# Three-layer compressed interaction network over gathered embeddings with a dense top

A Trainium2 kernel in raw Bass, and a series of changes to it. Each change is traced through the code, then its result is given.

Embedding rows are gathered and stored to `x_rows`, then reloaded per block of 8 samples into `x_pairs` and `x_rep`. The vector engine forms pairwise products, the scalar engine writes their float32r heads, the vector engine writes the remainders as tails, and the tensor engine accumulates both against weights that were split the same way into head and tail halves. Weights arrive in 16 chunks (0 and 1 for layer 0, 2 to 8 for layer 1, 9 to 15 for layer 2); each is loaded into the tail half of `weights`, split by `split_heads` and finished by `split_tails` in turns named by `split_after`. Step `i` runs layer 0 of block `i`, layer 1 of block `i - 1` and layer 2 of block `i - 2`, with `turn` transposing results for the next layer and reducing folded ones for `z_t`. Counting semaphores such as `products_made`, `heads_made`, `tails_made`, `groups_used`, `weight_heads` and `weight_tails` order the engines.

## The inputs

The reference program's inputs, by name, type and shape:

~~~text
dense_ctx: float32 [512, 16]
ids: int32 [512, 40]
tbl_0: float32 [12500, 32]
tbl_1: float32 [1000, 32]
tbl_2: float32 [1250, 32]
tbl_3: float32 [1250, 32]
tbl_4: float32 [12500, 32]
tbl_5: float32 [1000, 32]
tbl_6: float32 [12500, 32]
tbl_7: float32 [1250, 32]
tbl_8: float32 [125000, 32]
tbl_9: float32 [1250, 32]
tbl_10: float32 [1250, 32]
tbl_11: float32 [12500, 32]
tbl_12: float32 [1250, 32]
tbl_13: float32 [12500, 32]
tbl_14: float32 [1250, 32]
tbl_15: float32 [125000, 32]
tbl_16: float32 [125000, 32]
tbl_17: float32 [125000, 32]
tbl_18: float32 [1250, 32]
tbl_19: float32 [12500, 32]
tbl_20: float32 [12500, 32]
tbl_21: float32 [12500, 32]
tbl_22: float32 [125000, 32]
tbl_23: float32 [12500, 32]
tbl_24: float32 [1000, 32]
tbl_25: float32 [12500, 32]
tbl_26: float32 [1250, 32]
tbl_27: float32 [1000, 32]
tbl_28: float32 [12500, 32]
tbl_29: float32 [1250, 32]
tbl_30: float32 [1250, 32]
tbl_31: float32 [12500, 32]
tbl_32: float32 [1250, 32]
tbl_33: float32 [12500, 32]
tbl_34: float32 [125000, 32]
tbl_35: float32 [1000, 32]
tbl_36: float32 [1250, 32]
tbl_37: float32 [12500, 32]
tbl_38: float32 [1250, 32]
tbl_39: float32 [1250, 32]
W_top1: float32 [416, 512]
b_top1: float32 [512]
W_top2: float32 [512, 256]
b_top2: float32 [256]
W_top3: float32 [256, 1]
L0_rec_W0: float32 [200, 1600]
L0_rec_b0: float32 [200]
L0_rec_W1: float32 [200, 4000]
L0_rec_b1: float32 [200]
L0_rec_W2: float32 [200, 4000]
L0_rec_b2: float32 [200]
~~~

## The kernel

This version passes the check below.

~~~python
from collections import namedtuple
from contextlib import ExitStack
import numpy as np
import concourse.bass as bass
from concourse import mybir
F32 = mybir.dt.float32
F32R = mybir.dt.float32r
I32 = mybir.dt.int32
ALU = mybir.AluOpType
ACT = mybir.ActivationFunctionType
FIELDS = 40
DIM = 32
LAYER = 200
HALF = LAYER // 2
DENSE = 16
TOP1, TOP2 = 512, 256
COLS = 256
BLOCK = COLS // DIM
CG = COLS // 128
DIM_HALF = DIM // CG
FLD_PART = 128 // (CG * BLOCK)
FLD_DMA = FIELDS // FLD_PART
SHIFTS = 3
TILES0 = (FIELDS // 2 + 1) // SHIFTS
PAIRS0 = SHIFTS * FIELDS
REPEATED = -(-(SHIFTS * TILES0 - 1) // FLD_PART)
ROWS_X = FIELDS + REPEATED * FLD_PART
HID_IN, FLD_IN = 25, 5
HID_OUT, FLD_OUT = HALF // HID_IN, FIELDS // FLD_IN
HID_MAIN = HID_IN - 1
MAIN = HID_MAIN * FLD_IN
PAIRS = HID_IN * FLD_IN
TILES = HID_OUT * FLD_OUT
GROUP = 4
FLD_HALVES = FLD_OUT // GROUP
GROUPS = TILES // GROUP
GROUPS0 = 2
TILE_BASE = (0, TILES0, TILES0 + TILES)
ALL_TILES = TILES0 + 2 * TILES
OPERAND_ROWS = (PAIRS0 + 1, PAIRS + 1, PAIRS + 1)
PRODUCT_RING, HEADS_RING = 6, 4
RING = 12
PREP_TILES = 5
EARLY_LOADS, AHEAD_LOADS = 5, 3
FIRST = 4
Q_PARTS = 4
Place = namedtuple("Place", "group ring slot parity")
def cin_kernel(nc, ids, table, w0a, w0b, w1, w2, dense_t, wt1z, wt1d, wt2, wt3, bt1, bt2,
               ident_in, sum16_in, ones_in, out):
    blocks = ids.shape[1] - 1
    batch = blocks * BLOCK
    duos = blocks // 2
    assert blocks >= 6
    last_groups = GROUPS0 + 2 * GROUPS
    def place(layer, block, odd=None):
        if odd is None:
            i = block + layer
            group = slot = 0
            for k in range(i):
                for lay, n in ((0, GROUPS0), (1, GROUPS), (2, GROUPS)):
                    if 0 <= k - lay < blocks:
                        group, slot = group + n, slot + 1
            for lay, n in ((0, GROUPS0), (1, GROUPS))[:layer]:
                if 0 <= i - lay < blocks:
                    group, slot = group + n, slot + 1
            return Place(group, group % RING, slot, slot % 2)
        at = place(layer, 4 + odd)
        return Place(block * last_groups + (at.group - (4 + odd) * last_groups), at.ring,
                     block * 3 + (at.slot - (4 + odd) * 3), at.parity)
    total_groups = blocks * last_groups
    total_slots = blocks * 3
    ctx = ExitStack()
    with ctx:
        def sb(name, shape, dt=F32):
            return ctx.enter_context(nc.sbuf_tensor(name, shape, dt))
        def ps(name, shape, dt=F32):
            return ctx.enter_context(nc.psum_tensor(name, shape, dt))
        def sem(name):
            return ctx.enter_context(nc.semaphore(name))
        x_rows = nc.dram_tensor("x_rows", [duos, 2 * ROWS_X, COLS], F32, kind="Internal").ap()
        with nc.sbuf_tensor("raw_weights", [128, ALL_TILES, 2 * LAYER], F32) as raw_weights:
            pass
        weights = sb("weights", [128, ALL_TILES, 2 * LAYER], F32R)
        x_pairs = sb("x_pairs", [128, 1 + TILES0, COLS])
        x_rep = sb("x_rep", [128, 2, FLD_OUT, COLS])
        hid_rep = [sb(f"hid_rep{n}", [128, HID_OUT, COLS]) for n in (1, 2)]
        with nc.sbuf_tensor("product", [128, PRODUCT_RING, GROUP, COLS], F32) as product:
            pass
        tails = sb("tails", [128, PRODUCT_RING, GROUP, COLS], F32R)
        heads = sb("heads", [128, HEADS_RING, GROUP, COLS], F32R)
        acc_copy = sb("acc_copy", [128, CG, 2 * LAYER])
        y_relu = sb("y_relu", [128, 2, CG, LAYER])
        y_fold = sb("y_fold", [128, 2, LAYER])
        hid = [sb(f"hid{n}", [HALF, COLS]) for n in (1, 2)]
        z_t = sb("z_t", [HALF + DENSE, Q_PARTS, batch])
        gathered = sb("gathered", [128, FIRST, FLD_DMA, DIM_HALF])
        rows_all = sb("rows_all", [128, blocks + 1, FLD_DMA], I32)
        marker = sb("marker", [1, blocks])
        ident = sb("ident", [128, 128])
        sum16 = sb("sum16", [128, BLOCK])
        wt3_sb = sb("wt3_sb", [128, TOP2 // 128])
        bt1_sb = sb("bt1_sb", [128, TOP1 // 128])
        bt2_sb = sb("bt2_sb", [128, TOP2 // 128])
        wt1z_sb = x_pairs[0:HALF + DENSE, :, :].rearrange("p a c -> p (a c)").rearrange(
            "p (q n) -> p q n", q=Q_PARTS)
        wt2_sb = hid_rep[0][:, :, :]
        top1_act = product[:, :, :, :].rearrange("p a b c -> p (a b c)")[:, 0:TOP1 // 128 * batch].rearrange(
            "p (t n) -> p t n", t=TOP1 // 128)
        top2_act = hid_rep[1][:, :, :].rearrange("p a c -> p (a c)")[:, 0:TOP2 // 128 * batch].rearrange(
            "p (t n) -> p t n", t=TOP2 // 128)
        y_row = acc_copy[0:1, :, :].rearrange("p a c -> p (a c)")[:, 0:batch]
        acc = ps("acc", [128, 2, CG, 512])
        hid_ps = ps("hid_ps", [128, 2, 512])
        z_ps = ps("z_ps", [128, 2, 512])
        ids_loaded = sem("ids_loaded")
        consts_loaded = sem("consts_loaded")
        swapped_loaded = [sem(f"swapped_loaded{n}") for n in range(2)]
        prep_added = sem("prep_added")
        weight_heads = sem("weight_heads")
        weight_tails = sem("weight_tails")
        ones_loaded = sem("ones_loaded")
        hid_ones_loaded = sem("hid_ones_loaded")
        rows_ready = sem("rows_ready")
        x_gathered = sem("x_gathered")
        first_gathered = [sem(f"first_gathered{b}") for b in range(FIRST)]
        x_stored = sem("x_stored")
        first_stored = [sem(f"first_stored{b}") for b in range(FIRST)]
        blocks_stored = sem("blocks_stored")
        pairs_loaded = sem("pairs_loaded")
        x_rep_loaded = [[sem(f"x_rep_loaded{p}{h}") for h in range(FLD_HALVES)] for p in range(2)]
        hid_loaded = [[sem(f"hid_loaded{n}{half}") for half in range(2)] for n in (1, 2)]
        products_made = sem("products_made")
        heads_made = sem("heads_made")
        tails_made = sem("tails_made")
        groups_used = sem("groups_used")
        acc_copied = sem("acc_copied")
        y_summed = sem("y_summed")
        halves_summed = sem("halves_summed")
        y_relued = sem("y_relued")
        y_folded = sem("y_folded")
        y_turned = sem("y_turned")
        z_copied = sem("z_copied")
        hid_copied = [sem("hid_copied1"), sem("hid_copied2")]
        top_loaded = sem("top_loaded")
        top2_loaded = sem("top2_loaded")
        top1_done = sem("top1_done")
        top1_relued = sem("top1_relued")
        top2_done = sem("top2_done")
        top2_relued = sem("top2_relued")
        y_done = sem("y_done")
        y_copied = sem("y_copied")
        out_stored = sem("out_stored")
        PAIR_DMAS = 1 + SHIFTS
        X_REP_DMAS = 1 + GROUP
        HID_PART = HID_OUT // 2
        CONSTS = 6
        GATHERS, STORES = 16 * FLD_DMA, 16 * 2
        prep = [(0, GROUP, w0a[:, 0:GROUP, :]), (GROUP, TILES0 - GROUP, w0a[:, GROUP:TILES0, :])]
        for layer, w in ((1, w1), (2, w2)):
            for t in range(0, TILES, PREP_TILES):
                k = min(PREP_TILES, TILES - t)
                prep.append((TILE_BASE[layer] + t, k, w[:, t:t + k, :]))
        split_until = [2, 2 + -(-TILES // PREP_TILES), len(prep)]
        prep_loaded = [sem(f"prep_loaded{n}") for n in range(len(prep))]
        def split_after(i, layer=None, q=None):
            w1 = list(range(split_until[0], split_until[1]))
            w2 = list(range(split_until[1], split_until[2]))
            if i == "start":
                return list(range(split_until[0])) + w1[:3]
            if (i, layer) == (0, 0):
                return w1[3:4]
            if (i, layer) == (1, 1):
                return (w1[3 + q // 2:4 + q // 2] if q else []) + (w2[q // 2 - 2:q // 2 - 1] if q >= GROUPS // 2 else [])
            if (i, layer) == (2, 1):
                return w2[2 + q // 2:] if q == GROUPS - 2 else w2[2 + q // 2:3 + q // 2]
            return []
        def raw(n):
            t, k, _ = prep[n]
            return raw_weights[:, t:t + k, LAYER:2 * LAYER]
        def swapped(n):
            t, k, _ = prep[n]
            flat = hid_rep[n][:, :, :].rearrange("p a c -> p (a c)")
            return flat[:, 0:k * LAYER].rearrange("p (t o) -> p t o", o=LAYER)
        def slots_of(i, odd):
            slots = [(layer, where(layer, i, odd), i - layer) for layer in range(3)]
            if odd is None:
                before = [(layer, where(layer, i - 1, None), i - 1 - layer) for layer in range(3)]
                before = ([x for x in before if x[1]] or [None])[-1]
            else:
                at = slots[0][1]
                before = (2, Place(at.group - GROUPS, (at.ring - GROUPS) % RING, at.slot - 1, 1 - at.parity), i - 3)
            l0, l1, l2 = (x if x[1] else None for x in slots)
            return before, l0, l1, l2
        def above_zero(engine, semaphore, value):
            if not isinstance(value, int) or value > 0:
                engine.wait_ge(semaphore, value)
        def iterations(engine, step):
            for i in range(4):
                step(i, None)
            with engine.Fori(2, blocks // 2) as pair:
                step(pair * 2, 0)
                step(pair * 2 + 1, 1)
            step(blocks, None)
            step(blocks + 1, None)
        def where(layer, i, odd):
            if odd is None:
                return place(layer, i - layer) if 0 <= i - layer < blocks else None
            return place(layer, i - layer, (odd + layer) % 2)
        def dims(columns, c):
            return columns[:, c * 128:(c + 1) * 128]
        def group_tiles(layer, q):
            return TILES0 - GROUP if (layer, q) == (0, 1) else GROUP
        vector_slots = [place(0, 0).slot, place(1, blocks - 1).slot, place(2, blocks - 1).slot]
        block = ctx.enter_context(nc.Block())
        def stored_parts(b, buffer):
            rows = x_rows.rearrange("d (p r) c -> (d p) r c", p=2)[b, 0:ROWS_X, :]
            rows = rows.rearrange("(k f) (s j) -> (f s) k j", f=FLD_PART, j=DIM_HALF)
            return ((rows[:, 0:FLD_DMA, :], gathered[:, buffer, :, :]),
                    (rows[:, FLD_DMA:FLD_DMA + REPEATED, :], gathered[:, buffer, 0:REPEATED, :]))
        def block_rows(duo, parity, first, n):
            at = (parity % 2) * ROWS_X + first
            return x_rows[parity // 2:duos, :, :][duo, at:at + n, :]
        def hid_parts(n, g):
            parts = []
            for rows, first, maps in ((slice(0, MAIN), 0, HID_MAIN), (slice(MAIN, PAIRS), HID_MAIN, 1)):
                at = g * HID_IN + first
                parts.append((hid_rep[n][rows, g, :],
                              hid[n][at:at + maps, :].unsqueeze(1).to_broadcast([maps, FLD_IN, COLS])))
            return parts
        def pairs_parts(duo, parity):
            parts = [(x_pairs[0:PAIRS0, 0, :],
                      block_rows(duo, parity, 0, FIELDS).unsqueeze(1).to_broadcast([FIELDS, SHIFTS, COLS]))]
            for j in range(SHIFTS):
                rows = block_rows(duo, parity, j, FIELDS)
                parts.append((x_pairs[j:PAIRS0:SHIFTS, 1:1 + TILES0, :],
                              bass.AP(tensor=rows.tensor, offset=rows.offset,
                                      ap=[[COLS, FIELDS], [SHIFTS * COLS, TILES0], [1, COLS]])))
            return parts
        @block.sync
        def _(sp):
            def load_pairs(duo, parity):
                for part in pairs_parts(duo, parity):
                    sp.dma_start(*part).then_inc(pairs_loaded, 16)
            sp.dma_start(rows_all[:, :, :], ids).then_inc(ids_loaded, 16)
            for n in range(2):
                t, k, _ = prep[n]
                sp.dma_start(swapped(n), w0b[:, t:t + k, :]).then_inc(swapped_loaded[n], 16)
            for dst, src in ((ident[:, :], ident_in), (sum16[:, :], sum16_in), (z_t[HALF:HALF + DENSE, 0, :], dense_t),
                             (wt3_sb[:, :], wt3), (bt1_sb[:, :], bt1), (bt2_sb[:, :], bt2)):
                sp.dma_start(dst, src).then_inc(consts_loaded, 16)
            for row in (x_pairs[PAIRS0:PAIRS0 + 1, :, :].rearrange("p a c -> p (a c)"),
                        x_rep[PAIRS:PAIRS + 1, :, :, :].rearrange("p a b c -> p (a b c)")):
                sp.dma_start(row, ones_in[:, 0:row.shape[1]]).then_inc(ones_loaded, 16)
            def load_x_rep(duo, parity, half):
                groups = slice(half * GROUP, (half + 1) * GROUP)
                for g in reversed(range(half * GROUP, (half + 1) * GROUP)):
                    fields = block_rows(duo, parity, g * FLD_IN, FLD_IN)
                    sp.dma_start(x_rep[0:MAIN, parity, g, :],
                                 fields.unsqueeze(0).to_broadcast([HID_MAIN, FLD_IN, COLS])).then_inc(x_rep_loaded[parity][half], 16)
                rows = block_rows(duo, parity, half * GROUP * FLD_IN, FIELDS // FLD_HALVES)
                by_field = bass.AP(tensor=rows.tensor, offset=rows.offset,
                                   ap=[[COLS, FLD_IN], [FLD_IN * COLS, GROUP], [1, COLS]])
                sp.dma_start(x_rep[MAIN:PAIRS, parity, groups, :], by_field).then_inc(x_rep_loaded[parity][half], 16)
            sp.wait_ge(first_gathered[0], GATHERS)
            for part in stored_parts(0, 0)[:CG]:
                sp.dma_start(*part).then_inc(first_stored[0], 16)
            sp.wait_ge(first_stored[0], STORES)
            for part in pairs_parts(0, 0)[2:]:
                sp.dma_start(*part).then_inc(pairs_loaded, 16)
            sp.wait_ge(pairs_loaded, 16 * PAIR_DMAS)
            load_x_rep(0, 0, 0)
            sp.wait_ge(prep_added, 2)
            for n in range(2):
                row = hid_rep[n][PAIRS:PAIRS + 1, :, :].rearrange("p a c -> p (a c)")
                sp.dma_start(row, ones_in[:, 0:row.shape[1]]).then_inc(hid_ones_loaded, 16)
            def load_hid(n, groups=range(HID_OUT)):
                for g in groups:
                    for part in hid_parts(n, g):
                        sp.dma_start(*part).then_inc(hid_loaded[n][g // HID_PART], 16)
            def step(i, odd, duo=None):
                l0, l1, l2 = (where(layer, i, odd) for layer in range(3))
                whole = odd is not None
                parity = odd if whole else i % 2
                duo = duo if whole else i // 2
                if whole or i + 1 < blocks:
                    if whole:
                        sp.wait_ge(hid_copied[0], i + 1)
                    else:
                        sp.wait_ge(products_made, l0.group + GROUPS0)
                    if whole or i + 1 >= FIRST:
                        sp.wait_ge(blocks_stored, i + 1)
                    else:
                        sp.wait_ge(first_stored[i + 1], STORES)
                    load_pairs(duo, 1 + parity)
                if not whole and i == 0:
                    load_x_rep(0, 0, 1)
                if not whole and 0 < i < blocks and l2 is None:
                    for half in range(FLD_HALVES):
                        load_x_rep(duo, parity, half)
                if whole or i < blocks:
                    if not whole:
                        sp.wait_ge(hid_copied[0], i + 1)
                    if l1 is not None:
                        sp.wait_ge(products_made, l1.group + GROUPS)
                    load_hid(0, (0, 2, 3) if not whole and i == 0 else range(HID_OUT))
                    for half in range(FLD_HALVES) if l2 is not None else ():
                        sp.wait_ge(products_made, l2.group + (half + 1) * HID_OUT)
                        load_x_rep(duo, parity, half)
                if l1 is not None:
                    sp.wait_ge(hid_copied[1], i)
                    if l2 is not None:
                        sp.wait_ge(products_made, l2.group + GROUPS)
                    load_hid(1)
            for i in range(4):
                step(i, None)
            with sp.Fori(2, duos - 1) as duo:
                step(duo * 2, 0, duo)
                step(duo * 2 + 1, 1, duo)
            step(blocks - 2, None)
            step(blocks - 1, None)
            sp.wait_ge(products_made, place(0, blocks - 1).group + GROUPS0)
            sp.dma_start(wt1z_sb[0:HALF, :, :], wt1z).then_inc(top_loaded, 16)
            sp.dma_start(wt1z_sb[HALF:HALF + DENSE, 0, :], wt1d).then_inc(top_loaded, 16)
            step(blocks, None)
            sp.wait_ge(products_made, place(1, blocks - 1).group + GROUPS)
            sp.dma_start(wt2_sb, wt2).then_inc(top2_loaded, 16)
            sp.wait_ge(y_copied, 1)
            sp.dma_start(out.rearrange("b o -> o b"), y_row).then_inc(out_stored, 16)
            sp.wait_ge(out_stored, 16)
        @block.gpsimd
        def _(pool):
            def gather(buffer, k, rows, done):
                pool.indirect_dma_start(gathered[:, buffer, k, :], None, table,
                                        bass.IndirectOffsetOnAxis(rows, 0)).then_inc(done, 16)
            def add(s):
                if s in vector_slots:
                    return
                pool.wait_ge(acc_copied, s + 1)
                pool.dma_start(acc_copy[:, :, 0:LAYER], acc_copy[:, :, LAYER:2 * LAYER],
                               accum_op=ALU.add).then_inc(y_summed, 16)
            pool.wait_ge(rows_ready, 1)
            for b in range(FIRST):
                for k in range(FLD_DMA):
                    gather(b, k, rows_all[:, b, k:k + 1], first_gathered[b])
            for b in range(2, FIRST):
                pool.wait_ge(first_gathered[b], GATHERS)
                for part in stored_parts(b, b):
                    pool.dma_start(*part).then_inc(first_stored[b], 16)
            add(0)
            for b in range(1, FIRST):
                pool.wait_ge(first_stored[b], STORES)
            pool.memset(marker[:, 0:1], 0.0).then_inc(blocks_stored, FIRST - 1)
            pool.wait_ge(first_stored[0], STORES)
            for b in range(FIRST, blocks):
                first = 1 + (b - FIRST) * 3
                add(first)
                for k in range(FLD_DMA):
                    gather(0, k, rows_all[:, b, k:k + 1], x_gathered)
                pool.wait_ge(x_gathered, (b - (FIRST - 1)) * GATHERS)
                add(first + 1)
                add(first + 2)
                for part in stored_parts(b, 0):
                    pool.dma_start(*part).then_inc(x_stored, 16)
                pool.wait_ge(x_stored, (b - (FIRST - 1)) * STORES)
                pool.memset(marker[:, b:b + 1], 0.0).then_inc(blocks_stored, 1)
            for s in range(1 + (blocks - FIRST) * 3, total_slots):
                add(s)
        @block.scalar
        def _(act):
            loads = [0]
            def load_weights(until):
                while loads[0] < min(until, len(prep)):
                    n = loads[0]
                    act.dma_start(raw(n), prep[n][2]).then_inc(prep_loaded[n], 16)
                    loads[0] += 1
            def split_heads(*chunks_now):
                for n in chunks_now:
                    t, k, _ = prep[n]
                    if n < 2:
                        act.wait_ge(prep_added, n + 1)
                    else:
                        act.wait_ge(prep_loaded[n], 16)
                    act.activation(weights[:, t:t + k, 0:LAYER], raw(n), ACT.Copy).then_inc(weight_heads, 1)
                    if n >= split_until[1]:
                        load_weights(n + 1 + AHEAD_LOADS)
            load_weights(EARLY_LOADS)
            *before_store, before_pairs, behind_pairs = split_after("start")
            split_heads(*before_store)
            act.wait_ge(first_gathered[0], GATHERS)
            for part in stored_parts(0, 0)[CG:]:
                act.dma_start(*part).then_inc(first_stored[0], 16)
            split_heads(before_pairs)
            act.wait_ge(first_stored[0], STORES)
            for part in pairs_parts(0, 0)[:2]:
                act.dma_start(*part).then_inc(pairs_loaded, 16)
            split_heads(behind_pairs)
            act.wait_ge(first_gathered[1], GATHERS)
            for part in stored_parts(1, 1):
                act.dma_start(*part).then_inc(first_stored[1], 16)
            act.wait_ge(pairs_loaded, 16 * PAIR_DMAS)
            load_weights(split_until[0] + 4)
            def make_heads(layer, at, b, q):
                g, ring = at.group + q, (at.ring + q) % RING
                tiles = group_tiles(layer, q)
                act.wait_ge(products_made, g + 1)
                above_zero(act, groups_used, g - (HEADS_RING - 1))
                rows = OPERAND_ROWS[layer]
                act.activation(heads[0:rows, ring % HEADS_RING, 0:tiles, :], product[0:rows, ring % PRODUCT_RING, 0:tiles, :],
                               ACT.Copy).then_inc(heads_made, 1)
            def copy_acc(layer, at, b):
                act.wait_ge(groups_used, at.group + (GROUPS, GROUPS0)[layer == 0])
                above_zero(act, y_relued, at.slot)
                act.activation(acc_copy[:, :, :], acc[:, at.parity, :, 0:2 * LAYER], ACT.Copy).then_inc(acc_copied, 1)
            def relu(layer, at, b):
                if at.slot in vector_slots if isinstance(at.slot, int) else False:
                    act.wait_ge(halves_summed, vector_slots.index(at.slot) + 1)
                else:
                    act.wait_ge(y_summed, (at.slot - (isinstance(at.slot, int) and at.slot > vector_slots[1])) * 16)
                above_zero(act, y_turned, at.slot - 1)
                act.activation(y_relu[:, at.parity, :, :], acc_copy[:, :, 0:LAYER], ACT.Relu).then_inc(y_relued, 1)
            def copy_turned(layer, at, b):
                act.wait_ge(y_turned, at.slot + 1)
                cols = slice(b * BLOCK, (b + 1) * BLOCK) if isinstance(b, int) else bass.ds(b * BLOCK, BLOCK)
                if layer < 2:
                    for half in range(2):
                        above_zero(act, hid_loaded[layer][half], b * (32 * HID_PART))
                    act.activation(hid[layer][:, :], hid_ps[0:HALF, layer, 0:COLS], ACT.Copy).then_inc(hid_copied[layer], 1)
                    act.activation(z_t[0:HALF, layer, cols], z_ps[0:HALF, at.parity, 0:BLOCK], ACT.Copy).then_inc(z_copied, 1)
                else:
                    act.activation(z_t[0:HALF, 2:4, cols],
                                   z_ps[0:HALF, at.parity, 0:2 * BLOCK].rearrange("p (q b) -> p q b", q=2),
                                   ACT.Copy).then_inc(z_copied, 1)
            def last_heads_and_results(slot, previous):
                for q in range(3):
                    make_heads(*slot, q)
                copy_acc(*previous)
                relu(*previous)
                make_heads(*slot, 3)
                copy_turned(*previous)
                for q in range(4, GROUPS):
                    make_heads(*slot, q)
            def heads_and_results(slot, previous):
                for q in range(4):
                    make_heads(*slot, q)
                copy_acc(*previous)
                make_heads(*slot, 4)
                make_heads(*slot, 5)
                relu(*previous)
                make_heads(*slot, 6)
                make_heads(*slot, 7)
                copy_turned(*previous)
            def step(i, odd):
                before, l0, l1, l2 = slots_of(i, odd)
                first, second = (l1, l2) if l1 else (l2, None)
                if first and not l0:
                    heads_and_results(first, before)
                    if second:
                        last_heads_and_results(second, first)
                    return
                if before and before[0] == 0:
                    copy_acc(*before)
                    relu(*before)
                    copy_turned(*before)
                    act.wait_ge(hid_copied[0], 1)
                    for part in hid_parts(0, 1):
                        act.dma_start(*part).then_inc(hid_loaded[0][0], 16)
                    make_heads(*l0, 0)
                    make_heads(*l0, 1)
                    before = None
                    load_weights(split_until[1])
                elif l0:
                    make_heads(*l0, 0)
                    make_heads(*l0, 1)
                    split_heads(*(split_after(i, 0, 0) if odd is None else ()))
                def split_now(q):
                    return split_after(i, 1, q) if odd is None and l1 else ()
                split_heads(*split_now(0))
                for q in range(2) if first else ():
                    make_heads(*first, q)
                if odd is None and i == 1:
                    load_weights(split_until[1] + AHEAD_LOADS)
                if before:
                    copy_acc(*before)
                split_heads(*split_now(2))
                for q in range(2, 4) if first else ():
                    make_heads(*first, q)
                if before:
                    relu(*before)
                if l0 and first:
                    copy_acc(*l0)
                split_heads(*split_now(4))
                for q in range(4, 6) if first else ():
                    make_heads(*first, q)
                if before and (before[0] < 2 or not l0):
                    copy_turned(*before)
                    before = None
                split_heads(*split_now(6))
                if first:
                    make_heads(*first, 6)
                if l0 and first:
                    relu(*l0)
                if first:
                    make_heads(*first, 7)
                for q in range(2) if second else ():
                    make_heads(*second, q)
                if l0 and before:
                    copy_turned(*before)
                if l0 and first:
                    copy_turned(*l0)
                if second:
                    for q in range(2, 4):
                        make_heads(*second, q)
                    copy_acc(*first)
                    make_heads(*second, 4)
                    make_heads(*second, 5)
                    relu(*first)
                    make_heads(*second, 6)
                    make_heads(*second, 7)
                    copy_turned(*first)
            iterations(act, step)
            step(blocks + 2, None)
            act.wait_ge(consts_loaded, 16 * CONSTS)
            act.wait_ge(groups_used, total_groups)
            for t in range(TOP1 // 128):
                act.wait_ge(top1_done, t + 1)
                act.activation(top1_act[:, t, :], acc[:, t // CG, t % CG, 0:batch], ACT.Relu,
                               bias=bt1_sb[:, t:t + 1]).then_inc(top1_relued, 1)
            for t in range(TOP2 // 128):
                act.wait_ge(top2_done, t + 1)
                act.activation(top2_act[:, t, :], hid_ps[:, t, 0:batch], ACT.Relu,
                               bias=bt2_sb[:, t:t + 1]).then_inc(top2_relued, 1)
            act.wait_ge(y_done, 1)
            act.activation(y_row, z_ps[0:1, 0, 0:batch], ACT.Copy).then_inc(y_copied, 1)
        @block.vector
        def _(dve):
            dve.wait_ge(ids_loaded, 16)
            dve.tensor_tensor(rows_all[:, 0:blocks, :], rows_all[:, 0:blocks, :],
                              rows_all[:, blocks:blocks + 1, :].to_broadcast([128, blocks, FLD_DMA]), ALU.add).then_inc(rows_ready, 1)
            def split_tails(*chunks_now):
                for n in chunks_now:
                    t, k, _ = prep[n]
                    dve.wait_ge(weight_heads, n + 1)
                    dve.tensor_tensor(weights[:, t:t + k, LAYER:2 * LAYER], raw(n),
                                      weights[:, t:t + k, 0:LAYER].bitcast(F32), ALU.subtract).then_inc(weight_tails, 1)
            for n in range(2):
                dve.wait_ge(prep_loaded[n], 16)
                dve.wait_ge(swapped_loaded[n], 16)
                dve.tensor_tensor(raw(n), raw(n), swapped(n), ALU.add).then_inc(prep_added, 1)
            split_tails(*split_after("start"))
            def make_products(layer, at, q, b, parity):
                g, place0 = at.group + q, (at.ring + q) % PRODUCT_RING
                rows = OPERAND_ROWS[layer]
                out = product[0:rows, place0:place0 + 2, :, :]
                if layer == 0:
                    dve.wait_ge(pairs_loaded, (b + 1) * (16 * PAIR_DMAS))
                    first = x_pairs[0:rows, 0, :].unsqueeze(1).to_broadcast([rows, TILES0, COLS])
                    second = x_pairs[0:rows, 1:1 + TILES0, :]
                    out = out.rearrange("p a b c -> p (a b) c")[:, 0:TILES0, :]
                else:
                    half, hid_block = q // HID_OUT, q % HID_OUT
                    if q < HID_OUT:
                        dve.wait_ge(hid_loaded[layer - 1][hid_block // HID_PART], (b + 1) * (32 * HID_PART))
                    if q == 0 and isinstance(b, int) and b == 0:
                        dve.wait_ge(hid_ones_loaded, 16 * 2)
                    if hid_block == 0 and layer == 1:
                        if isinstance(b, int):
                            dve.wait_ge(x_rep_loaded[parity][half], (b // 2 + 1) * (16 * X_REP_DMAS))
                        else:
                            dve.wait_ge(x_rep_loaded[parity][half], (b - parity + 2) * (8 * X_REP_DMAS))
                    shape = [rows, 2, GROUP, COLS]
                    first = hid_rep[layer - 1][0:rows, hid_block:hid_block + 2, :].unsqueeze(2).to_broadcast(shape)
                    second = x_rep[0:rows, parity, half * GROUP:(half + 1) * GROUP, :].unsqueeze(1).to_broadcast(shape)
                above_zero(dve, groups_used, g - (PRODUCT_RING - 2))
                if q == 0 and isinstance(b, int) and b == 0:
                    tiles = ((0, GROUP), (GROUP, TILES0)) if layer == 0 else ((0, 1), (1, 2))
                    for a, z in tiles:
                        dve.tensor_tensor(out[:, a:z], first[:, a:z], second[:, a:z], ALU.mult).then_inc(products_made, 1)
                    return
                dve.tensor_tensor(out, first, second, ALU.mult).then_inc(products_made, 2)
            def make_tails(layer, q, g, ring):
                tiles, rows = group_tiles(layer, q), OPERAND_ROWS[layer]
                dve.wait_ge(heads_made, g + 1)
                dve.tensor_tensor(tails[0:rows, ring % PRODUCT_RING, 0:tiles, :],
                                  product[0:rows, ring % PRODUCT_RING, 0:tiles, :],
                                  heads[0:rows, ring % HEADS_RING, 0:tiles, :].bitcast(F32),
                                  ALU.subtract).then_inc(tails_made, 1)
            previous = [None]
            def sum_halves(layer, at, b):
                dve.wait_ge(acc_copied, at.slot + 1)
                dve.tensor_tensor(acc_copy[:, :, 0:LAYER], acc_copy[:, :, 0:LAYER], acc_copy[:, :, LAYER:2 * LAYER],
                                  ALU.add).then_inc(halves_summed, 1)
            def fold(layer, at, b):
                first = HALF if layer < 2 else 0
                dve.wait_ge(y_relued, at.slot + 1)
                above_zero(dve, y_turned, at.slot - 1)
                dve.tensor_tensor(y_fold[:, at.parity, first:LAYER], y_relu[:, at.parity, 0, first:LAYER],
                                  y_relu[:, at.parity, 1, first:LAYER],
                                  ALU.add).then_inc(y_folded, 1)
            def make_previous_tails(g, ring, between=None):
                layer, q = previous[0]
                make_tails(layer, q, g - 2, (ring - 2) % RING)
                if between:
                    fold(*between)
                make_tails(layer, q + 1, g - 1, (ring - 1) % RING)
                previous[0] = None
            def step(i, odd):
                before, l0, l1, l2 = slots_of(i, odd)
                first, second = (l1, l2) if l1 else (l2, None)
                for layer in range(3):
                    at = where(layer, i, odd)
                    if at is None:
                        continue
                    parity = (i - layer) % 2 if odd is None else (odd + layer) % 2
                    for q in range(0, (GROUPS, GROUPS0)[layer == 0], 2):
                        last_turn = odd is None and i == blocks and layer == 2
                        if last_turn and q == 4:
                            sum_halves(*first)
                        make_products(layer, at, q, i - layer, parity)
                        if last_turn and q == 4:
                            fold(*first)
                        between = None
                        if first and layer == first[0] and q == 4 and before and before[0] > 0:
                            between = before
                        if second and layer == second[0] and q == 6 and not last_turn:
                            between = first
                        if previous[0]:
                            make_previous_tails(at.group + q, at.ring + q, between)
                            if l0 and first and layer == first[0] and q == 6:
                                fold(*l0)
                        previous[0] = (layer, q)
                        if odd is None and (i == 0 or i == 1 and (layer, q) in ((0, 0), (1, 0))):
                            make_previous_tails(at.group + 2, at.ring + 2)
                        if odd is None:
                            split_tails(*split_after(i, layer, q))
                if odd is None and i == 0:
                    sum_halves(*l0)
                    fold(*l0)
            dve.wait_ge(ones_loaded, 16 * 2)
            iterations(dve, step)
            make_previous_tails(total_groups, total_groups)
            sum_halves(2, place(2, blocks - 1), blocks - 1)
            fold(2, place(2, blocks - 1), blocks - 1)
        @block.tensor
        def _(pe):
            pe.wait_ge(consts_loaded, 16 * CONSTS)
            def accumulate(layer, at, b, q):
                g, ring = at.group + q, (at.ring + q) % RING
                rows, last_q = OPERAND_ROWS[layer], (GROUPS, GROUPS0)[layer == 0] - 1
                if isinstance(b, int) and b == 0:
                    pe.wait_ge(weight_tails, split_until[0] + q - 1 if layer == 0 else
                               split_until[layer - 1] + (GROUP * q + GROUP - 1) // PREP_TILES + 1)
                if q == 0:
                    above_zero(pe, acc_copied, at.slot - 1)
                pe.wait_ge(tails_made, g + 1)
                tiles = group_tiles(layer, q)
                for k in range(tiles):
                    w = weights[0:rows, TILE_BASE[layer] + GROUP * q + k, :]
                    for c in range(CG):
                        nc.tensor.matmul(acc[:, at.parity, c, 0:2 * LAYER], dims(heads[0:rows, ring % HEADS_RING, k, :], c), w,
                                         start=(q == 0 and k == 0), stop=False)
                        last = nc.tensor.matmul(acc[:, at.parity, c, LAYER:2 * LAYER], dims(tails[0:rows, ring % PRODUCT_RING, k, :], c),
                                                w[:, 0:LAYER], start=False, stop=(q == last_q and k == tiles - 1))
                last.then_inc(groups_used, 1)
            def turn(layer, at, b):
                pe.wait_ge(y_relued, at.slot + 1)
                above_zero(pe, z_copied, at.slot - 1)
                if layer < 2:
                    above_zero(pe, hid_copied[layer], b)
                    for c in range(CG):
                        nc.tensor.transpose(dims(hid_ps[0:HALF, layer, 0:COLS], c), y_relu[:, at.parity, c, 0:HALF],
                                            ident[:, :])
                pe.wait_ge(y_folded, at.slot + 1)
                for n, first in enumerate((HALF,) if layer < 2 else (0, HALF)):
                    last = nc.tensor.matmul(z_ps[0:HALF, at.parity, n * BLOCK:(n + 1) * BLOCK],
                                            y_fold[:, at.parity, first:first + HALF], sum16[:, :], start=True, stop=True)
                last.then_inc(y_turned, 1)
            def step(i, odd):
                before, l0, l1, l2 = slots_of(i, odd)
                first, second = (l1, l2) if l1 else (l2, None)
                if before and before[0] == 0:
                    turn(*before)
                    before = None
                if l0:
                    accumulate(*l0, 0)
                    accumulate(*l0, 1)
                if l0 and first:
                    accumulate(*first, 0)
                    accumulate(*first, 1)
                if l0 and before and before[0] < 2:
                    turn(*before)
                    before = None
                for q in (range(2, 5) if l0 else range(4)) if first else ():
                    accumulate(*first, q)
                if before and not l0:
                    turn(*before)
                if l0 and before:
                    turn(*before)
                if l0 and first:
                    turn(*l0)
                for q in range(5 if l0 else 4, GROUPS) if first else ():
                    accumulate(*first, q)
                if second:
                    turn_at = 4 if l0 else 2
                    for q in range(turn_at):
                        accumulate(*second, q)
                    turn(*first)
                    for q in range(turn_at, GROUPS):
                        accumulate(*second, q)
            iterations(pe, step)
            def top1(t, parts, end=False):
                bank, cols = acc[:, t // CG, t % CG, 0:batch], slice(t * 128, (t + 1) * 128)
                for q in parts:
                    rows = HALF + DENSE if q == 0 else HALF
                    last = nc.tensor.matmul(bank, wt1z_sb[0:rows, q, cols], z_t[0:rows, q, :],
                                            start=(q == 0), stop=(q == Q_PARTS - 1))
                if end:
                    last.then_inc(top1_done, 1)
            last_slot = place(2, blocks - 1)
            assert last_slot.parity == 1
            pe.wait_ge(top_loaded, 16 * 2)
            pe.wait_ge(acc_copied, total_slots - 1)
            pe.wait_ge(z_copied, total_slots - 1)
            for t in range(CG):
                top1(t, (0, 1))
            turn(2, last_slot, blocks - 1)
            pe.wait_ge(acc_copied, total_slots)
            for t in range(CG, 2 * CG):
                top1(t, (0, 1))
            pe.wait_ge(z_copied, total_slots)
            for t in range(2 * CG):
                top1(t, (2, 3), end=True)
            pe.wait_ge(top2_loaded, 16)
            for k in range(TOP1 // 128):
                pe.wait_ge(top1_relued, k + 1)
                for t in range(TOP2 // 128):
                    last = nc.tensor.matmul(hid_ps[:, t, 0:batch], wt2_sb[:, k, t * 128:(t + 1) * 128], top1_act[:, k, :],
                                            start=(k == 0), stop=(k == TOP1 // 128 - 1))
                    if k == TOP1 // 128 - 1:
                        last.then_inc(top2_done, 1)
            for k in range(TOP2 // 128):
                pe.wait_ge(top2_relued, k + 1)
                last = nc.tensor.matmul(z_ps[0:1, 0, 0:batch], wt3_sb[:, k:k + 1], top2_act[:, k, :],
                                        start=(k == 0), stop=(k == TOP2 // 128 - 1))
            last.then_inc(y_done, 1)
def lay_out(inputs):
    def arr(name):
        return np.asarray(inputs[name])
    shift = np.arange(SHIFTS)[:, None, None] + SHIFTS * np.arange(TILES0)[None, None, :]
    i = np.arange(FIELDS)[None, :, None]
    i, m = np.broadcast_arrays(i, (i + shift) % FIELDS)
    w = arr("L0_rec_W0").reshape(LAYER, FIELDS, FIELDS)
    w0a = np.zeros((128, TILES0, LAYER), w.dtype)
    w0b = np.zeros((128, TILES0, LAYER), w.dtype)
    w0a[:PAIRS0] = w[:, i, m].transpose(2, 1, 3, 0).reshape(PAIRS0, TILES0, LAYER)
    w0a[PAIRS0, 0] = arr("L0_rec_b0")
    w0b[:PAIRS0] = w[:, m, i].transpose(2, 1, 3, 0).reshape(PAIRS0, TILES0, LAYER)
    w0b[0:PAIRS0:SHIFTS, 0] = 0
    w0b[SHIFTS - 1:PAIRS0:SHIFTS, TILES0 - 1] = 0
    batch = arr("ids").shape[0]
    ids = arr("ids").reshape(batch // BLOCK, BLOCK, FLD_DMA, FLD_PART).transpose(3, 1, 0, 2)
    ids = np.broadcast_to(ids[:, None], (FLD_PART, CG) + ids.shape[1:]).reshape(128, batch // BLOCK, FLD_DMA)
    packed = {"w0a": w0a, "w0b": w0b}
    for n in (1, 2):
        w = arr(f"L0_rec_W{n}").reshape(LAYER, HID_OUT, HID_IN, FLD_HALVES, GROUP, FLD_IN)
        full = np.zeros((128, TILES, LAYER), w.dtype)
        full[:PAIRS] = w.transpose(2, 5, 3, 1, 4, 0).reshape(PAIRS, TILES, LAYER)
        full[PAIRS, 0] = arr(f"L0_rec_b{n}")
        packed[f"w{n}"] = full
    wt1 = arr("W_top1")
    packed["dense_t"] = np.ascontiguousarray(arr("dense_ctx").T)
    packed["wt1z"] = np.ascontiguousarray(wt1[:2 * LAYER].reshape(Q_PARTS, HALF, TOP1).transpose(1, 0, 2))
    packed["wt1d"] = np.ascontiguousarray(wt1[2 * LAYER:])
    packed["wt2"] = np.ascontiguousarray(arr("W_top2").reshape(TOP1 // 128, 128, TOP2).transpose(1, 0, 2))
    packed["wt3"] = np.ascontiguousarray(arr("W_top3").reshape(TOP2 // 128, 128).T)
    packed["bt1"] = np.ascontiguousarray(arr("b_top1").reshape(TOP1 // 128, 128).T)
    packed["bt2"] = np.ascontiguousarray(arr("b_top2").reshape(TOP2 // 128, 128).T)
    packed["ident"] = np.eye(128, dtype=np.float32)
    packed["sum16"] = np.repeat(np.eye(BLOCK, dtype=np.float32), DIM_HALF, axis=0)
    tables = [arr(f"tbl_{f}") for f in range(FIELDS)]
    table = np.concatenate(tables)
    packed["table"] = np.concatenate([table[:, c * DIM_HALF:(c + 1) * DIM_HALF] for c in range(CG)])
    firsts = np.cumsum([0] + [t.shape[0] for t in tables[:-1]]).astype(np.int32)
    firsts = firsts.reshape(FLD_DMA, FLD_PART).T[:, None, None, :]
    firsts = firsts + (len(table) * np.arange(CG, dtype=np.int32))[None, :, None, None]
    firsts = np.broadcast_to(firsts, (FLD_PART, CG, BLOCK, FLD_DMA)).reshape(128, FLD_DMA)
    packed["ids"] = np.ascontiguousarray(np.concatenate([ids, firsts[:, None, :].astype(ids.dtype)], axis=1))
    packed["ones"] = np.ones((1, 2 * FLD_OUT * COLS), np.float32)
    return packed
def build(nc, packed, batch):
    def dram(name):
        a = packed[name]
        return nc.dram_tensor(f"in_{name}", a.shape, mybir.dt.from_np(a.dtype), kind="ExternalInput").ap()
    args = {name: dram(name) for name in packed}
    out = nc.dram_tensor("out_y", (batch, 1), F32, kind="ExternalOutput").ap()
    cin_kernel(nc, args["ids"], args["table"], args["w0a"], args["w0b"], args["w1"],
               args["w2"], args["dense_t"], args["wt1z"], args["wt1d"], args["wt2"], args["wt3"], args["bt1"],
               args["bt2"], args["ident"], args["sum16"], args["ones"], out)
def kernel(**inputs):
    import concourse.bacc as bacc
    from concourse.bass_utils import run_bass_kernel_spmd
    packed = lay_out(inputs)
    nc = bacc.Bacc("TRN2", target_bir_lowering=False, num_devices=1)
    build(nc, packed, packed["dense_t"].shape[1])
    r = run_bass_kernel_spmd(nc, [{f"in_{name}": a for name, a in packed.items()}], core_ids=[0])
    return r.results[0]["out_y"]
~~~

## The check

Each version is built for the chip and then run in the instruction-level simulator with its race detector on. The run must end, and the outputs must be finite and agree with the reference within bounds. A version can fail by a data race (a PSUM bank conflict among them), a semaphore race, a deadlock, NaN or inf, wrong values, a read of memory that it has not written, or a refusal by the build. The simulator fills memory that was never written with NaN and refuses most reads of bytes that still belong to an earlier tile.

## Change 1, to the kernel above

~~~diff
--- before.py
+++ after.py
@@ -43,6 +43,7 @@
 PREP_TILES = 5
 EARLY_LOADS, AHEAD_LOADS = 5, 3
 FIRST = 4
+BUSY = 9
 Q_PARTS = 4
 Place = namedtuple("Place", "group ring slot parity")
 def cin_kernel(nc, ids, table, w0a, w0b, w1, w2, dense_t, wt1z, wt1d, wt2, wt3, bt1, bt2,
@@ -170,7 +171,7 @@
             if (i, layer) == (0, 0):
                 return w1[3:4]
             if (i, layer) == (1, 1):
-                return (w1[3 + q // 2:4 + q // 2] if q else []) + (w2[q // 2 - 2:q // 2 - 1] if q >= GROUPS // 2 else [])
+                return w1[4 + q // 2:5 + q // 2] + (w2[q // 2 - 2:q // 2 - 1] if q >= GROUPS // 2 else [])
             if (i, layer) == (2, 1):
                 return w2[2 + q // 2:] if q == GROUPS - 2 else w2[2 + q // 2:3 + q // 2]
             return []
@@ -384,16 +385,13 @@
                     if n >= split_until[1]:
                         load_weights(n + 1 + AHEAD_LOADS)
             load_weights(EARLY_LOADS)
-            *before_store, before_pairs, behind_pairs = split_after("start")
-            split_heads(*before_store)
+            split_heads(*split_after("start"))
             act.wait_ge(first_gathered[0], GATHERS)
             for part in stored_parts(0, 0)[CG:]:
                 act.dma_start(*part).then_inc(first_stored[0], 16)
-            split_heads(before_pairs)
             act.wait_ge(first_stored[0], STORES)
             for part in pairs_parts(0, 0)[:2]:
                 act.dma_start(*part).then_inc(pairs_loaded, 16)
-            split_heads(behind_pairs)
             act.wait_ge(first_gathered[1], GATHERS)
             for part in stored_parts(1, 1):
                 act.dma_start(*part).then_inc(first_stored[1], 16)
@@ -467,10 +465,12 @@
                     make_heads(*l0, 0)
                     make_heads(*l0, 1)
                     before = None
-                    load_weights(split_until[1])
+                    split_heads(*split_after(i, 0, 0))
                 elif l0:
                     make_heads(*l0, 0)
                     make_heads(*l0, 1)
+                    if odd is None and i == 0:
+                        load_weights(split_until[1])
                     split_heads(*(split_after(i, 0, 0) if odd is None else ()))
                 def split_now(q):
                     return split_after(i, 1, q) if odd is None and l1 else ()
@@ -674,12 +674,18 @@
                     last = nc.tensor.matmul(z_ps[0:HALF, at.parity, n * BLOCK:(n + 1) * BLOCK],
                                             y_fold[:, at.parity, first:first + HALF], sum16[:, :], start=True, stop=True)
                 last.then_inc(y_turned, 1)
+            def keep_busy(b):
+                pe.wait_ge(pairs_loaded, (b + 1) * 16 * PAIR_DMAS)
+                for _ in range(BUSY):
+                    nc.tensor.matmul(hid_ps[:, 1, 0:128], ident[:, :], ident[:, :], start=True, stop=True)
             def step(i, odd):
                 before, l0, l1, l2 = slots_of(i, odd)
                 first, second = (l1, l2) if l1 else (l2, None)
                 if before and before[0] == 0:
                     turn(*before)
                     before = None
+                if odd is None and i < 2:
+                    keep_busy(i)
                 if l0:
                     accumulate(*l0, 0)
                     accumulate(*l0, 1)
~~~

The change splits the five starting weight chunks ahead of the scalar engine's wait on `first_gathered[0]`, moves the `load_weights(split_until[1])` call to step 0, shifts the `w1` chunks in `split_after`, and adds scratch matmuls in `keep_busy`. Two things are to be checked: whether each chunk's load is issued before `split_heads` waits on its `prep_loaded`, and whether `hid_ps[:, 1, 0:128]` holds no live value when `keep_busy` writes it.

`split_after("start")` is chunks 0 to 4, and `load_weights(EARLY_LOADS)` issues exactly those five. `load_weights(split_until[0] + 4)` adds chunk 5. Step 0 now calls `load_weights(split_until[1])`, which issues 6, 7 and 8, before it splits chunk 5. Step 1 splits 6 at `split_now(0)`, 7 at `q` 2, and 8 and 9 at `q` 4. Chunk 9 is issued by `load_weights(split_until[1] + AHEAD_LOADS)`, ahead of `split_now(2)`. Each wait on `prep_loaded` has its DMA earlier in the scalar program.

`hid_ps[:, 1, ...]` serves `turn` and `copy_turned` of layer 1, and the top layers at the end. Layer 1's first `turn` is the `before` of step 2, after both `keep_busy` calls, and it writes all 256 columns that `copy_turned` reads. In step 1 the scalar engine reads `hid_ps[0:HALF, 0, ...]`, another bank. `keep_busy(1)` waits for 128 on `pairs_loaded`; block 1's loads need `products_made` at 2 and `first_stored[1]`, neither of which needs the tensor engine. The scratch write meets no live value.

Verdict: it passes the check.

Result: the version passed the check.

## Change 2, to the kernel above

~~~diff
--- before.py
+++ after.py
@@ -393,7 +393,6 @@
             act.wait_ge(first_stored[0], STORES)
             for part in pairs_parts(0, 0)[:2]:
                 act.dma_start(*part).then_inc(pairs_loaded, 16)
-            split_heads(behind_pairs)
             act.wait_ge(first_gathered[1], GATHERS)
             for part in stored_parts(1, 1):
                 act.dma_start(*part).then_inc(first_stored[1], 16)
~~~

The change removes the scalar engine's call `split_heads(behind_pairs)`, which followed its two loads into `x_pairs` for block 0. Two things are to be checked: whether the head half of every chunk in `split_after("start")` is still written into `weights`, and whether the `weight_heads` count that the starting `split_tails` waits for is reached without products the vector engine has yet to make.

The starting list is [0, 1, 2, 3, 4]: `before_store` takes 0, 1 and 2, `before_pairs` is 3 and `behind_pairs` is 4. The removed call was the only one that splits chunk 4, so its head half is never written. That is one fault, but the vector engine can read that half only after the wait that precedes the subtract, and that wait decides first.

For chunk 4, `split_tails` executes `dve.wait_ge(weight_heads, n + 1)`, a wait for 5. The scalar engine has split 0, 1, 2 and 3, which gives 4. Its next split is chunk 5 in step 0, behind `make_heads(*l0, 0)`, whose `act.wait_ge(products_made, g + 1)` asks for 1. The first product comes from `make_products` in the vector engine's step 0, and that stands behind `split_tails(*split_after("start"))`. So the vector engine holds the product until a fifth head, and the scalar engine holds the fifth head until a product. The tensor engine waits for a first `tails_made`, and nothing moves.

Verdict: it deadlocks.

Result: the version deadlocked.

~~~text
DeadlockException: Deadlock detected!
simulate(): machine quiescent with 45 timeline(s) still parked — deadlock:
  core 0 I-2165: parked on SemWait { wait: SyncWait { sync_type: semaphore, id: 130, ant_name: Some("products_made"), wait_mode: sem_ge_imm, wait_value: Some(1), wait_reg: None }, receive_overhead_ns: 8 }
  core 0 I-2167: parked on DeviceAcquire { device: Engine { engine: Activation, component: WAIT_STAGE }, role: OTHER, parts: DeviceParts { mask: 65535, mode: 0 } }
  core 0 I-2169: parked on DeviceAcquire { device: Engine { engine: Activation, component: WAIT_STAGE }, role: OTHER, parts: DeviceParts { mask: 65535, mode: 0 } }
  core 0 I-2171: parked on DeviceAcquire { device: Engine { engine: Activation, component: WAIT_STAGE }, role: OTHER, parts: DeviceParts { mask: 65535, mode: 0 } }
[cut]
~~~

## Change 3, to the kernel above

~~~diff
--- before.py
+++ after.py
@@ -43,6 +43,7 @@
 PREP_TILES = 5
 EARLY_LOADS, AHEAD_LOADS = 5, 3
 FIRST = 4
+BUSY = 9
 Q_PARTS = 4
 Place = namedtuple("Place", "group ring slot parity")
 def cin_kernel(nc, ids, table, w0a, w0b, w1, w2, dense_t, wt1z, wt1d, wt2, wt3, bt1, bt2,
@@ -674,12 +675,18 @@
                     last = nc.tensor.matmul(z_ps[0:HALF, at.parity, n * BLOCK:(n + 1) * BLOCK],
                                             y_fold[:, at.parity, first:first + HALF], sum16[:, :], start=True, stop=True)
                 last.then_inc(y_turned, 1)
+            def keep_busy(b):
+                pe.wait_ge(pairs_loaded, (b + 1) * 16 * PAIR_DMAS)
+                for _ in range(BUSY):
+                    nc.tensor.matmul(hid_ps[:, 1, 0:128], ident[:, :], ident[:, :], start=True, stop=True)
             def step(i, odd):
                 before, l0, l1, l2 = slots_of(i, odd)
                 first, second = (l1, l2) if l1 else (l2, None)
                 if before and before[0] == 0:
                     turn(*before)
                     before = None
+                if odd is None and i < 2:
+                    keep_busy(i)
                 if l0:
                     accumulate(*l0, 0)
                     accumulate(*l0, 1)
~~~

The change adds `keep_busy`, which waits on `pairs_loaded` and issues nine matmuls of `ident` into `hid_ps[:, 1, 0:128]` in the tensor engine's first two steps. Two things are to be checked: whether the loads counted by `pairs_loaded` can complete without further tensor engine work, and whether no pending write or read of `hid_ps[:, 1]` overlaps these matmuls.

`keep_busy(0)` waits for 64 on `pairs_loaded`. Block 0's four loads are two on `sp` and two on `act`, behind gathers, stores and, on `act`, the splits of chunks 0 to 3, none of which needs the tensor engine. `keep_busy(1)` waits for 128. Block 1's four loads stand in `sp` step 0 behind `products_made` at 2 and `first_stored[1]`. Block 0's two products have no positive `groups_used` wait, since 0 - 4 is negative, and the store of block 1 is issued by `act` before its steps. Both counts are reached while the tensor engine waits.

`hid_ps[:, 1]` is one 2 KiB bank, used by layer 1 and by the top layers at the end. In steps 0 and 1 the only `turn` calls are for layer 0, which writes `hid_ps[0:HALF, 0, ...]`, a different bank, and `copy_turned` reads that one. Layer 1's first `turn` is in step 2, behind the scratch matmuls on the same queue; the Trainium skill, "TensorE: Matmul & The Clock Gate", says matmuls start and complete in program order. It transposes over all 256 columns that are read. No access overlaps.

Verdict: it passes the check.

Result: the version passed the check.

## Change 4, on top of change 1

~~~diff
--- before.py
+++ after.py
@@ -171,7 +171,7 @@
             if (i, layer) == (0, 0):
                 return w1[3:4]
             if (i, layer) == (1, 1):
-                return w1[4 + q // 2:5 + q // 2] + (w2[q // 2 - 2:q // 2 - 1] if q >= GROUPS // 2 else [])
+                return (w1[3 + q // 2:4 + q // 2] if q else []) + (w2[q // 2 - 2:q // 2 - 1] if q >= GROUPS // 2 else [])
             if (i, layer) == (2, 1):
                 return w2[2 + q // 2:] if q == GROUPS - 2 else w2[2 + q // 2:3 + q // 2]
             return []
@@ -465,7 +465,7 @@
                     make_heads(*l0, 0)
                     make_heads(*l0, 1)
                     before = None
-                    split_heads(*split_after(i, 0, 0))
+                    load_weights(split_until[1])
                 elif l0:
                     make_heads(*l0, 0)
                     make_heads(*l0, 1)
~~~

The change returns the `w1` chunks in `split_after` to their earlier turns and puts `load_weights(split_until[1])` back in place of the `split_heads` call in step 1. Two things are to be checked: whether `weight_tails` and `tails_made` together cover every chunk that `accumulate` reads when `w2` chunks interleave with `w1`, and whether each chunk is still loaded exactly once before its split.

The returned turns split 6 at `q` 2, 7 and 9 at `q` 4, and 8 and 10 at `q` 6. The tail of chunk 9 waits for `weight_heads` at 10; that tenth head is chunk 8 in `split_now(6)`, behind `make_heads` 4 and 5, whose products precede this tail, so the tail of chunk 8 after it, whose own wait is 9, finds its head too. Nine counts on `weight_tails` can mean 0 to 7 and 9. `accumulate` of layer 1 at `q` 7 reads chunks 7 and 8 and waits for 9, but also for `tails_made` at 12. Group 11's tail is written in step 2, after `split_tails` of 8 and 10 in the vector program. The Trainium skill, "PSUM — Partial Sum Buffer", calls that queue strict FIFO, so chunk 8 is finished. Layer 2 starts at 10, which is chunks 0 to 9.

`loads` counts 5, then 6, then 9 in step 0. The restored `load_weights(split_until[1])` finds 9 and issues nothing. The next call reaches 12, and the splits of 9, 10, 11 and 12 issue 12, 13, 14 and 15. Each chunk is loaded once, ahead of its split.

Verdict: it passes the check.

Result: the version passed the check.

## Change 5, on top of change 1

~~~diff
--- before.py
+++ after.py
@@ -469,8 +469,6 @@
                 elif l0:
                     make_heads(*l0, 0)
                     make_heads(*l0, 1)
-                    if odd is None and i == 0:
-                        load_weights(split_until[1])
                     split_heads(*(split_after(i, 0, 0) if odd is None else ()))
                 def split_now(q):
                     return split_after(i, 1, q) if odd is None and l1 else ()
~~~

The change removes the scalar engine's `load_weights(split_until[1])` call from step 0. Two things are to be checked: whether the loads of the remaining `w1` chunks are issued on the scalar queue before `split_heads` waits on their `prep_loaded`, and whether `split_tails` in step 1 gets its `weight_heads` counts without waiting on work behind it.

`load_weights(EARLY_LOADS)` issues chunks 0 to 4 and `load_weights(split_until[0] + 4)` issues chunk 5, so `loads` stands at 6. Step 0 splits chunk 5, and `split_heads` issues further loads only for `n >= split_until[1]`, which is 9. In step 1 the call `split_heads(*split_after(i, 0, 0))` receives an empty list. Then `split_now(0)` returns [6], and the scalar engine waits for 16 on `prep_loaded[6]`. The next load call, `load_weights(split_until[1] + AHEAD_LOADS)`, stands behind that wait and behind two `make_heads` in the same scalar program. The wait needs a DMA that only the waiting engine can issue.

The vector engine does not reach its wait for `weight_heads` at 7. In step 1 it makes the products of groups 4 and 5, then `make_tails` asks for `heads_made` at 5; four heads exist, and the fifth is behind the scalar wait. The tensor engine needs `tails_made` at 5, and `sp` needs `hid_copied[0]` at 2, from a later `copy_turned`. All four stay parked.

Verdict: it deadlocks.

Result: the version deadlocked.

~~~text
DeadlockException: Deadlock detected!
simulate(): machine quiescent with 41 timeline(s) still parked — deadlock:
  core 0 I-113: parked on SemWait { wait: SyncWait { sync_type: semaphore, id: 141, ant_name: Some("hid_copied1"), wait_mode: sem_ge_imm, wait_value: Some(2), wait_reg: None }, receive_overhead_ns: 0 }
  core 0 I-2187: parked on SemWait { wait: SyncWait { sync_type: semaphore, id: 158, ant_name: Some("prep_loaded6"), wait_mode: sem_ge_imm, wait_value: Some(16), wait_reg: None }, receive_overhead_ns: 8 }
  core 0 I-2189: parked on DeviceAcquire { device: Engine { engine: Activation, component: WAIT_STAGE }, role: OTHER, parts: DeviceParts { mask: 65535, mode: 0 } }
[cut]
~~~
